# A change to a kernel

A Trainium2 kernel in raw Bass. Each change is traced through the code before it is run; then its result is given, and at the end why.

## The inputs

From the reference program:

~~~python
kernel_name = 'mk_audio_tower_d2_tok_aud1d256_r4_f2f723'
~~~

The reference program's inputs, by name, type and shape:

~~~text
x: float32 [16, 4096]
L0_attn_Wq: float32 [64, 256]
L0_attn_Wkv: float32 [64, 512]
L0_attn_Wout: float32 [256, 64]
L0_attn_bout: float32 [64]
L0_attn_Wg: float32 [64, 256]
L0_attn_bg: float32 [256]
L0_attn_lq1: float32 [16]
L0_attn_lk1: float32 [16]
L0_attn_lq2: float32 [16]
L0_attn_lk2: float32 [16]
L0_attn_ln_gamma: float32 [32]
L0_attn_ln_beta: float32 [32]
L0_ffn_Wr: float32 [64, 8]
L0_ffn_br: float32 [8]
L0_ffn_W1: float32 [8, 64, 128]
L0_ffn_b1: float32 [8, 128]
L0_ffn_W2: float32 [8, 128, 64]
L0_ffn_b2: float32 [8, 64]
L0_ffn_gamma: float32 [64]
L0_ffn_beta: float32 [64]
L1_attn_Wk: float32 [64, 64]
L1_attn_bk: float32 [64]
L1_attn_Wq: float32 [64, 64]
L1_attn_bq: float32 [64]
L1_attn_Wv: float32 [64, 64]
L1_attn_bv: float32 [64]
L1_attn_Wr: float32 [64, 64]
L1_attn_br: float32 [64]
L1_ffn_sW1: float32 [64, 64]
L1_ffn_sb1: float32 [64]
L1_ffn_sW2: float32 [64, 128]
L1_ffn_sb2: float32 [128]
L1_ffn_sW3: float32 [128, 64]
L1_ffn_sb3: float32 [64]
L1_ffn_eW1: float32 [4, 64, 128]
L1_ffn_eb1: float32 [4, 128]
L1_ffn_eW2: float32 [4, 128, 64]
L1_ffn_eb2: float32 [4, 64]
L1_ffn_eW3: float32 [4, 64, 64]
L1_ffn_eb3: float32 [4, 64]
L1_ffn_gW: float32 [64, 4]
L1_ffn_gb: float32 [4]
~~~

## The kernel

This version passes the check below. Parts that the changes do not touch are left out, as marked.

~~~python
import math
from contextlib import ExitStack
import numpy as np
import concourse.bass as bass
from concourse import mybir
F32 = mybir.dt.float32
BF16 = mybir.dt.bfloat16
ALU = mybir.AluOpType
ACT = mybir.ActivationFunctionType
AX = mybir.AxisListType
B = 16
L = 4096
# ... lines 13 to 25 left out
VH = 32
# ... lines 27 to 60 left out
    def link(self, instruction):
        self.step(instruction)
        self.wait()
def shape_constants():
# ... lines 65 to 97 left out
    average = np.kron(np.eye(128 // VH), np.full((VH, VH), 1.0 / VH)).astype(np.float32)
# ... lines 99 to 106 left out
def build_tower(nc, x, k64, wout, bout, bg, lq1, lk1, lq2, lk2, ln_gamma, ln_beta,
# ... lines 108 to 111 left out
    NQKVG = 4 * 256
    NW1 = NE * FH
    NM1 = D + ME * MH + ME
    NK64 = NQKVG + NW1 + NM1
    KQ = TILES // 4
    with ExitStack() as ctx:
# ... lines 118 to 140 left out
        WS = sb("WS", [128, 3, NK64], BF16)
        WF = sb("WF", [128, NK64])
# ... lines 143 to 151 left out
        consts_in = sem("consts_in"); ident_in = sem("ident_in"); windows_in = sem("windows_in"); weights_in = sem("weights_in")
# ... lines 153 to 170 left out
        q_taken = sem("q_taken"); k_taken = sem("k_taken"); q_second = sem("q_second"); k_second = sem("k_second"); v_copied = sem("v_copied")
        q_parts = sem("q_parts"); k_parts = sem("k_parts")
        q_written = sem("q_written"); k_written = sem("k_written")
        stacks_in = [sem("stacks_in_even"), sem("stacks_in_odd")]
        scores_done = sem("scores_done"); maxes_taken = sem("maxes_taken")
        max_parts = sem("max_parts"); max_turned = sem("max_turned"); max_copied = sem("max_copied")
        max_rows_in = [sem("max_rows_in_first"), sem("max_rows_in_second")]
        scoresT_done = sem("scoresT_done"); exps_ready = sem("exps_ready")
        quad_done = sem("quad_done"); inv_ready = sem("inv_ready"); quad_scaled = sem("quad_scaled")
        heads_out = sem("heads_out");
        squares_taken = sem("squares_taken"); var_done = sem("var_done"); hrstd_ready = sem("hrstd_ready")
        head_normed = sem("head_normed"); gated = sem("gated"); wout_done = sem("wout_done")
        h_updated = sem("h_updated"); act_chain2 = sem("act_chain2"); act_logs = sem("act_logs")
        max_chain = sem("max_chain"); ones_made = sem("ones_made"); late_weights = sem("late_weights")
        one = ExitStack()
        with one:
            def sa(name, shape, dt=F32):
                return one.enter_context(nc.sbuf_tensor(name, shape, dt))
            W = sa("W", [128, TILES, 32])
            SW = sa("SW", [128, KQ, TP])
            TX = sa("TX", [128, 2, KQ, TP])
            TP2 = sa("TP2", [128, 2, KQ, TP])
            TG = sa("TG", [128, 2, KQ, TP])
            SQ = sa("SQ", [128, TILES, D])
            MG = sa("MG", [128, TILES, BINS])
            MZ = sa("MZ", [128, TILES, BINS])
            ML = sa("ML", [128, TILES, BINS])
            XC = sa("XC", [128, TILES, D])
            XS = sa("XS", [128, TILES, 3 * D], BF16)
            WM8 = sa("WM8", [128, 8])
            values_centered = sem("values_centered"); weights_first = sem("weights_first")
            block = one.enter_context(nc.Block("front"))
            @block.sync
            def _(sp):
                sp.wait_ge(windows_zeroed, 1)
                def src(offset, n, width):
                    return bass.AP(tensor=x.tensor, offset=offset, ap=[[HOP, n], [L, B], [1, width]])
                tiles = W[:].rearrange("p (b j) s -> p j b s", j=2)
                for lo, hi in ((0, 112), (112, LAST)):
                    sp.dma_start(tiles[1 + lo:1 + hi, 0, :, 0:TAPS], src(HOP * (1 + lo) - 1, hi - lo, TAPS)).then_inc(windows_in, 16)
                    sp.dma_start(tiles[lo:hi, 1, :, 0:TAPS], src(HOP * (TP + lo) - 1, hi - lo, TAPS)).then_inc(windows_in, 16)
                sp.dma_start(tiles[0:1, 0, :, 1:TAPS], src(0, 1, TAPS - 1)).then_inc(windows_in, 16)
                sp.dma_start(tiles[0:1, 0, :, 0:1], src(0, 1, 1), allow_slow_non_contiguous=True).then_inc(windows_in, 16)
                for half in (0, 64):
                    sp.dma_start(WF[half:half + 64, :], k64).then_inc(weights_in, 16)
                sp.dma_start(WO[:], wout.rearrange("(g p) n -> p g n", g=2)).then_inc(small_in, 16)
                sp.dma_start(BO[:], bass.AP(tensor=bout.tensor, offset=0, ap=[[0, 128], [1, D]])).then_inc(small_in, 16)
                for n, v in enumerate((lq1, lk1, lq2, lk2)):
                    sp.dma_start(LV[:, n, :], bass.AP(tensor=v.tensor, offset=0, ap=[[0, 128], [1, DH]])).then_inc(small_in, 16)
            @block.scalar
            def _(act):
                nc.scalar.preload_act_table_set("natural_log_exp_and_others")
                act.dma_start(ident[:], c_ident).then_inc(ident_in, 16)
                act.dma_start(taps[:], c_taps).then_inc(consts_in, 16)
                act.dma_start(shift[:], c_shift).then_inc(consts_in, 16)
                act.dma_start(dft[:], c_dft).then_inc(consts_in, 16)
                act.dma_start(average[:], c_average).then_inc(consts_in, 16)
                act.dma_start(BG[:], bg.rearrange("(g p) -> p g", g=2), allow_slow_non_contiguous=True).then_inc(small_in, 16)
                for n, v in enumerate((ln_gamma, ln_beta)):
                    act.dma_start(GB[:, n:n + 1], bass.AP(tensor=v.tensor, offset=0, ap=[[0, 4], [1, VH], [1, 1]]), allow_slow_non_contiguous=True).then_inc(small_in, 16)
                chain = Chain(act, act_chain)
# ... lines 232 to 239 stand in the diff
                    part = (slice(None), u, slice(4 * n, 4 * n + 4), slice(None))
                    chain.step(nc.scalar.activation(TG[part], TX[part], ACT.Square, bias=bias[:, 0:1]))
# ... lines 242 to 247 stand in the diff
                nc.scalar.copy(WS[:, 0, NQKVG:NK64], WF[:, NQKVG:NK64]).then_inc(weights_first, 1)
                halves = [slice(0, B), slice(B, TILES)]
                for n in range(2):
                    act.wait_ge(power_ready, n + 1)
                    nc.scalar.activation(MG[:, halves[n], :], SQ[:, halves[n], 0:BINS], ACT.Sqrt).then_inc(magnitude_ready, 1)
                for n in range(2):
                    act.wait_ge(excess_ready, n + 1)
                    nc.scalar.activation(MZ[:, halves[n], :], MZ[:, halves[n], :], ACT.Sigmoid).then_inc(mask_ready, 1)
                nc.scalar.preload_act_table_set("natural_log_exp_and_others")
                for n in range(2):
                    part = (slice(None), halves[n], slice(None))
                    act.wait_ge(gap_ready, n + 1)
                    chain.link(nc.scalar.activation(ML[part], ML[part], ACT.Abs))
                    chain.link(nc.scalar.activation(ML[part], ML[part], ACT.Exp, scale=-1.0))
                    nc.scalar.activation(ML[part], ML[part], ACT.Ln, bias=bias[:, 3:4]).then_inc(log_ready, 1)
                act.wait_ge(lam_products, 2)
                nc.scalar.activation(LS[:, 2:4], LS[:, 0:2], ACT.Exp).then_inc(lam_exps, 1)
                for n in range(2):
                    part = (slice(None), halves[n], slice(None))
                    act.wait_ge(centered, n + 1)
                    nc.scalar.activation(SQ[part], XC[part], ACT.Square).then_inc(csq_ready, 1)
                for n in range(2):
                    act.wait_ge(var_ready, n + 1)
                    chain.link(nc.scalar.activation(st[:, 2, halves[n]], st[:, 1, halves[n]], ACT.Ln, scale=1.0 / D, bias=bias[:, 2:3]))
                    nc.scalar.activation(st[:, 3, halves[n]], st[:, 2, halves[n]], ACT.Exp, scale=-0.5).then_inc(rstd_ready, 1)
                for n in range(2):
                    act.wait_ge(normed, n + 1)
                    nc.scalar.copy(XS[:, halves[n], D:2 * D], XC[:, halves[n], :]).then_inc(x1_ready, 1)
                for n in range(2):
                    act.wait_ge(rest_ready, n + 1)
                    nc.scalar.copy(XS[:, halves[n], 0:D], XC[:, halves[n], :]).then_inc(x2_ready, 1)
                for k in range(4):
                    act.wait_ge(x_turned, k + 1)
                    nc.scalar.copy(XT[:, 0, 1024 * k:1024 * k + 1024], bank_bf16(k)).then_inc(xt0_copied, 1)
            @block.gpsimd
            def _(pool):
                nc.gpsimd.memset(W[:], 0.0).then_inc(windows_zeroed, 1)
                for n, value in enumerate((-0.7, 1.3, EPS, 1.0)):
                    m = nc.gpsimd.memset(bias[:, n:n + 1], value)
                m.then_inc(consts_made, 1)
                pool.wait_ge(ident_in, 16)
                nc.gpsimd.tensor_copy(identb[:], ident[:]).then_inc(consts_made, 1)
                chain = Chain(pool, pool_chain)
                pool.wait_ge(weights_first, 1)
                part = slice(0, NQKVG)
                chain.link(nc.gpsimd.tensor_tensor(WR[:, part], WF[:, part], WS[:, 0, part], ALU.subtract))
                chain.link(nc.gpsimd.tensor_copy(WS[:, 1, part], WR[:, part]))
                nc.gpsimd.tensor_tensor(WS[0:64, 2, part], WR[0:64, part], WS[0:64, 1, part], ALU.subtract).then_inc(weights_split, 1)
                pool.wait_ge(weights_split, 1)
                nc.gpsimd.tensor_copy(WS[64:128, 2, part], WS[64:128, 0, part]).then_inc(weights_split, 1)
                pool.wait_ge(weights_split, 2)
                pool.wait_ge(small_in, 16 * 9)
                chain.step(nc.gpsimd.tensor_scalar(GB[:, 2:4], GB[:, 0:2], 1.0 - LAMBDA_INIT, None, ALU.mult))
            @block.tensor
            def _(pe):
                pe.wait_ge(ident_in, 16); pe.wait_ge(consts_in, 64)
                pe.wait_ge(windows_in, 16 * 6)
                for q in range(KQ):
                    t = nc.tensor.transpose(PS[:, q // 4, 128 * (q % 4):128 * (q % 4) + 128], W[:, 4 * q:4 * q + 4, :], ident[:])
                    if q % 4 == 3:
                        t.then_inc(windows_turned, 1)
                for n in range(2):
                    pe.wait_ge(windows_copied, 2 if n else 1)
                    for u in range(2):
                        value, slope = ((2 + u, 4 + u), (6 + u, u))[n]
                        rhs = SW[:, 4 * n:4 * n + 4, :]
                        nc.tensor.matmul(PS[:, value, :], taps[:, u, :], rhs, start=True, stop=True)
                        nc.tensor.matmul(PS[:, slope, :], taps[:, 2 + u, :], rhs, start=True, stop=True).then_inc(interpolated, 1)
                for q in range(KQ):
                    for u in range(2):
                        pe.wait_ge(kernels_ready, 2 * (q // 4) + u + 1)
                        t = nc.tensor.matmul(PS[:, 2 + q // 2, 128 * (2 * (q % 2) + u):128 * (2 * (q % 2) + u) + 128],
                                             TX[:, u, q, :], dft[:], start=True, stop=True)
                    if q % 2:
                        t.then_inc(spectrum_done, 1)
                pe.wait_ge(consts_made, 2)
                for kind in range(2):
                    for k in range(4):
                        if k % 2 == 0:
                            pe.wait_ge((x2_ready, x_split)[kind], k // 2 + 1)
                        for t in range(8):
                            m = nc.tensor.transpose(bank_bf16(4 * kind + k)[:, 128 * t:128 * t + 128],
                                                    XS[:, 8 * k + t, D * kind:D * kind + 128], identb[:])
                        m.then_inc(x_turned, 1)
# ... lines 332 to 342 stand in the diff
                    value, slope = ((2 + u, 4 + u), (6 + u, u))[n]
                    part = (slice(None), u, slice(4 * n, 4 * n + 4), slice(None))
# ... lines 345 to 350 stand in the diff
                    nc.vector.tensor_tensor(TX[part], TP2[part], TG[part], ALU.add).then_inc(kernels_ready, 1)
                vec.wait_ge(small_in, 16 * 9)
                for n in range(2):
                    chain.link(nc.vector.tensor_tensor(LV[:, 2 * n, :], LV[:, 2 * n, :], LV[:, 2 * n + 1, :], ALU.mult))
                    nc.vector.tensor_reduce(LS[:, n:n + 1], LV[:, 2 * n, :], AX.X, ALU.add).then_inc(lam_products, 1)
                halves = [slice(0, B), slice(B, TILES)]
                for n in range(2):
                    vec.wait_ge(squares_ready, 2 * n + 2)
                    nc.vector.tensor_tensor(SQ[:, halves[n], 1:BINS - 1], SQ[:, halves[n], 1:BINS - 1], SQ[:, halves[n], BINS:D], ALU.add).then_inc(power_ready, 1)
                def peak(n):
                    return st[:, 0, halves[n]].unsqueeze(2).broadcast_to([128, B, BINS])
                for n in range(2):
                    vec.wait_ge(magnitude_ready, n + 1)
                    chain.link(nc.vector.tensor_reduce(st[:, 0, halves[n]], MG[:, halves[n], :], AX.X, ALU.max))
                    nc.vector.scalar_tensor_tensor(out=MZ[:, halves[n], :], in0=peak(n), scalar=-0.12, in1=MG[:, halves[n], :], op0=ALU.mult, op1=ALU.add).then_inc(excess_ready, 1)
                for n in range(2):
                    part = (slice(None), halves[n], slice(None))
                    vec.wait_ge(mask_ready, n + 1)
                    chain.link(nc.vector.tensor_tensor(MG[part], MG[part], MZ[part], ALU.mult))
                    nc.vector.scalar_tensor_tensor(out=ML[part], in0=peak(n), scalar=-0.9, in1=MG[part], op0=ALU.mult, op1=ALU.add).then_inc(gap_ready, 1)
                    chain.step(nc.vector.scalar_tensor_tensor(out=MZ[part], in0=peak(n), scalar=0.9, in1=MG[part], op0=ALU.mult, op1=ALU.min))
                chain.wait()
                for n in range(2):
                    vec.wait_ge(log_ready, n + 1)
                    chain.step(nc.vector.tensor_tensor(H[:, halves[n], 0:BINS], MZ[:, halves[n], :], ML[:, halves[n], :], ALU.subtract))
                    chain.link(nc.vector.tensor_tensor(H[:, halves[n], BINS:D], MZ[:, halves[n], BINS - 2:0:-1], ML[:, halves[n], BINS - 2:0:-1], ALU.subtract))
                    chain.link(nc.vector.tensor_reduce(st[:, 0, halves[n]], H[:, halves[n], :], AX.X, ALU.add))
                    nc.vector.scalar_tensor_tensor(out=XC[:, halves[n], :], in0=st[:, 0, halves[n]].unsqueeze(2).broadcast_to([128, B, D]), scalar=-1.0 / D,
                                                   in1=H[:, halves[n], :], op0=ALU.mult, op1=ALU.add).then_inc(centered, 1)
                for n in range(2):
                    vec.wait_ge(csq_ready, n + 1)
                    nc.vector.tensor_reduce(st[:, 1, halves[n]], SQ[:, halves[n], :], AX.X, ALU.add).then_inc(var_ready, 1)
                for n in range(2):
                    vec.wait_ge(rstd_ready, n + 1)
                    nc.vector.tensor_tensor(XC[:, halves[n], :], XC[:, halves[n], :], st[:, 3, halves[n]].unsqueeze(2).broadcast_to([128, B, D]), ALU.mult).then_inc(normed, 1)
                for n in range(2):
                    part = (slice(None), halves[n], slice(None))
                    vec.wait_ge(x1_ready, n + 1)
                    nc.vector.tensor_tensor(XC[part], XC[part], XS[:, halves[n], D:2 * D], ALU.subtract).then_inc(rest_ready, 1)
                for n in range(2):
                    part = (slice(None), halves[n], slice(None))
                    vec.wait_ge(x2_ready, n + 1)
                    nc.vector.tensor_tensor(XS[:, halves[n], 2 * D:3 * D], XC[part], XS[:, halves[n], 0:D], ALU.subtract).then_inc(x_split, 1)
                vec.wait_ge(lam_exps, 1)
                chain.link(nc.vector.tensor_tensor(LS[:, 4:5], LS[:, 3:4], LS[:, 2:3], ALU.subtract))
                chain.link(nc.vector.tensor_scalar(LS[:, 5:6], LS[:, 4:5], -LAMBDA_INIT, None, ALU.add))
                for k in range(4):
                    vec.wait_ge(x_turned, 4 + k + 1)
                    nc.vector.tensor_copy(XT[:, 1, 1024 * k:1024 * k + 1024], bank_bf16(4 + k)).then_inc(xt1_copied, 1)
        with ExitStack() as two:
            def sa(name, shape, dt=F32):
                return two.enter_context(nc.sbuf_tensor(name, shape, dt))
            QP = [sa(f"QP{p}", [128, 2, 3, 2, NTP], BF16) for p in range(2)]
            QR = sa("QR", [128, 2, 2, NTP])
            QS = [sa(f"QS{p}", [STACK + MAXROWS, SH, NTP], BF16) for p in range(2)]
            KS = [sa(f"KS{p}", [STACK + MAXROWS, SH, NTP], BF16) for p in range(2)]
            NM = sa("NM", [128, SH, 2])
            NP = sa("NP", [128, 2, 2, 3, SH // 2], BF16)
            NR = sa("NR", [128, 2, SH // 2])
            MT = [sa(f"MT{g}", [3 * SH // 2, 2, TP], BF16) for g in range(2)]
            EX = [sa(f"EX{p}", [128, 4, 2, NTP]) for p in range(2)]
            V = [sa(f"V{p}", [128, 2, 8 * VH]) for p in range(2)]
            ones = sa("ones", [128, VH])
# ... lines 414 to 429 left out
            class Signal:
                def __init__(self, i, c):
                    self.n = i * 2 + c if not isinstance(i, int) or i else c
                    self.p = c % 2
                    self.pair = i + c // 2 if not isinstance(i, int) or i or c >= 2 else 0
                    self.i, self.c = i, c
                def next(self, k):
                    return Signal(self.i, self.c + k)
# ... lines 438 to 440 left out
            def upto(value, most=B):
                return min(value, most) if isinstance(value, int) else value
            def schedule(eng, prologue, step, epilogue):
                prologue()
                step(Signal(0, 0), True, True, False)
                step(Signal(0, 1), True, True, True)
                with eng.Fori(0, B // 2 - 2) as i:
                    step(Signal(i, 2), True, True, True)
                    step(Signal(i, 3), True, True, True)
                step(Signal(0, B - 2), False, True, True)
                step(Signal(0, B - 1), False, False, True)
                epilogue()
            def left(eng, ops, t, which, taken, ready):
                eng.wait_ge(taken, t.n + 1)
                ops.tensor_tensor(QR[:, which], QR[:, which], QP[t.p][:, which, 0], ALU.subtract).then_inc(ready, 1)
            def third(eng, ops, t, which, second, ready):
                eng.wait_ge(second, t.n + 1)
                ops.tensor_tensor(QP[t.p][:, which, 2], QR[:, which], QP[t.p][:, which, 1], ALU.subtract).then_inc(ready, 1)
            def split(eng, ops, t):
                left(eng, ops, t, 0, q_taken, q_left)
                left(eng, ops, t, 1, k_taken, k_left)
                third(eng, ops, t, 0, q_second, q_parts)
                third(eng, ops, t, 1, k_second, k_parts)
            def split_keys_first(eng, ops, t):
                left(eng, ops, t, 1, k_taken, k_left)
                left(eng, ops, t, 0, q_taken, q_left)
                third(eng, ops, t, 1, k_second, k_parts)
                third(eng, ops, t, 0, q_second, q_parts)
            block = two.enter_context(nc.Block("attention"))
            @block.sync
            def _(sp):
                part = 2 * DH * 8 * NTP
                rows = 8 * NTP
                def park(t):
                    q_sc, k_sc = scratch[t.p, 0], scratch[t.p, 1]
                    for h in range(2):
                        wait_apart(sp, stack_in[t.p][h], t.pair * 96, sp_passed)
                    def queries():
                        sp.wait_ge(q_parts, t.n + 1)
                        sp.dma_start(q_sc.rearrange("s g d h t -> (d h) (s g) t"), QP[t.p][:, 0].rearrange("p s g t -> p (s g) t")).then_inc(q_written, 16)
                    def keys():
                        sp.wait_ge(k_parts, t.n + 1)
                        sp.dma_start(k_sc.rearrange("s g d h t -> (d h) (s g) t"), QP[t.p][:, 1].rearrange("p s g t -> p (s g) t")).then_inc(k_written, 16)
                    if isinstance(t.n, int) and t.n < 2:
                        queries()
                        keys()
                    else:
                        keys()
                        queries()
                def stack(t, g):
                    wait_apart(sp, q_written, (t.n + 1) * 16, sp_passed)
                    wait_apart(sp, k_written, (t.n + 1) * 16, sp_passed)
                    wait_apart(sp, scoresT_done, (t.n - 2) * 16 + 8 * (g + 1), sp_passed)
                    heads = slice(8 * g, 8 * g + 8)
                    q0, k0 = scratch[t.p, 0, 0, g].offset, scratch[t.p, 1, 0, g].offset
                    for dst, base, first, reps, pstep, at in ((QS, q0, 0, 3, 0, 0), (QS, q0, 1, 2, 0, 3), (QS, q0, 2, 1, 0, 5),
                                                              (KS, k0, 0, 3, part, 0), (KS, k0, 0, 2, part, 3), (KS, k0, 0, 1, part, 5)):
                        src = bass.AP(tensor=scratch.tensor, offset=base + first * part, ap=[[rows, DH], [pstep, reps], [1, rows]])
                        sp.dma_start(dst[t.p][DH * at:DH * (at + reps), heads, :], src).then_inc(stack_in[t.p][g], 16)
                def max_rows(t, g):
# ... lines 501 to 511 stand in the diff
                        park(b.next(2))
                        stack(b.next(2), 0)
                    if nxt:
                        max_rows(b.next(1), 0)
                    if front:
                        stack(b.next(2), 1)
                schedule(sp, prologue, step, lambda: None)
            @block.tensor
            def _(pe):
                def project_q(t):
                    after(pe, max_copied, t.n * 2 - 2)
                    after(pe, q_taken, t.n)
                    for m in range(2):
                        for s in range(3):
                            mm = nc.tensor.matmul(PS[:, 7, NTP * m:NTP * m + NTP], WS[:, s, 128 * m:128 * m + 128],
                                                  XT[:, s // 2, bass.ds(t.n * NTP, NTP)], start=(s == 0), stop=(s == 2))
                    mm.then_inc(q_done, 1)
                def project_k(t):
                    after(pe, h_updated, t.n - 3)
                    after(pe, k_taken, t.n)
                    for m in range(2):
                        for s in range(3):
                            mm = nc.tensor.matmul(PS[:, 6, NTP * m:NTP * m + NTP], WS[:, s, 256 + 128 * m:384 + 128 * m],
                                                  XT[:, s // 2, bass.ds(t.n * NTP, NTP)], start=(s == 0), stop=(s == 2))
                    mm.then_inc(k_done, 1)
                def project_v(t):
                    pe.wait_ge(q_taken, upto(t.n + 2))
                    after(pe, max_copied, t.n * 2)
                    for j in range(2):
                        for s in range(3):
                            mm = nc.tensor.matmul(PS[:, 7, 256 * j:256 * j + 256], XT[:, s // 2, bass.ds(t.n * NTP + TP * j, TP)],
                                                  WS[:, s, 512:768], start=(s == 0), stop=(s == 2))
                    mm.then_inc(v_done, 1)
                def turn_maxes(t, g):
                    if g == 0:
                        pe.wait_ge(v_copied, t.n + 1)
                    else:
                        pe.wait_ge(max_copied, t.n * 2 + 1)
                    wait_apart(pe, max_parts, t.n * 2 + (g + 1), pe_passed)
                    for j in range(2):
                        tr = nc.tensor.transpose(bank_bf16(7)[0:3 * HALF, TP * j:TP * j + TP], NP[:, g, j].rearrange("p s h -> p (s h)"), identb[:])
                    tr.then_inc(max_turned, 1)
                def head_variance(t):
                    pe.wait_ge(k_taken, upto(t.n + 4))
                    after(pe, h_updated, t.n)
                    pe.wait_ge(squares_taken, t.n + 1)
                    for g in range(2):
                        mm = nc.tensor.matmul(PS[:, 6, NTP * g:NTP * g + NTP], average[:], OQ[:, g, :], start=True, stop=True)
                    mm.then_inc(var_done, 1)
                def project_out(t):
                    pe.wait_ge(hrstd_ready, t.n + 1)
                    pe.wait_ge(gated, t.n + 1)
                    for j in range(2):
                        for g in range(2):
                            mm = nc.tensor.matmul(PS[:, 6, D * j:D * j + D], U[:, g, TP * j:TP * j + TP], WO[:, g, :], start=(g == 0), stop=(g == 1))
                    mm.then_inc(wout_done, 1)
                def scores(t, s):
                    if s % 8 == 0:
                        pe.wait_ge(stack_in[t.p][s // 8], t.pair * 96 + 96)
                    after(pe, maxes_taken, t.n * 16 + (s - 1))
# ... lines 572 to 581 left out
                def values(t, q, piece):
# ... lines 583 to 589 left out
                    for c in range(4):
                        head = 4 * (q // 2) + c
                        w = V[t.p][0:rows, j, VH * head:VH * head + VH] if half == 0 else ones[0:rows, :]
# ... lines 593 to 595 left out
                def prologue():
                    for c in range(2):
                        project_q(Signal(0, c))
                        project_k(Signal(0, c))
                    for n in range(GATES):
                        if n >= GATES_AHEAD:
                            for s in range(2 * (n - GATES_AHEAD), 2 * (n - GATES_AHEAD) + 2):
                                scores(Signal(0, 0), s)
                        after(pe, gates_used, n + 1 - GATE_BANKS)
                        half, part, bank = gate_place(n)
                        for s in range(3):
                            mm = nc.tensor.matmul(bank, WS[:, s, 768 + 128 * half:896 + 128 * half], XT[:, s // 2, part], start=(s == 0), stop=(s == 2))
                        mm.then_inc(gates_done, 1)
                        if n == GATES_AHEAD + 3:
                            project_v(Signal(0, 0))
                        if n == GATES_AHEAD + 4:
                            pe.wait_ge(ones_made, 3)
                            turn_maxes(Signal(0, 0), 0)
                    for s in range(2 * (GATES - GATES_AHEAD), SH):
                        scores(Signal(0, 0), s)
# ... lines 616 to 641 left out
                def epilogue():
                    last = Signal(0, B - 1)
# ... lines 644 to 649 left out
            def _(act):
# ... lines 651 to 695 left out
                def prologue():
                    for c in range(2):
                        q_take(Signal(0, c))
                        k_take(Signal(0, c))
                        second(Signal(0, c), 0, q_left, q_second)
                        second(Signal(0, c), 1, k_left, k_second)
                    for n in range(GATES):
# ... lines 703 to 705 left out
                        if n == GATES_AHEAD + 3:
                            v_copy(Signal(0, 0))
                        if n == GATES_AHEAD + 4:
                            max_copy(Signal(0, 0), 0)
# ... lines 710 to 739 left out
                def epilogue():
                    last = Signal(0, B - 1)
# ... lines 742 to 747 left out
            def _(vec):
# ... lines 749 to 760 left out
                def take_max(t, s):
                    vec.wait_ge(scores_done, t.n * 16 + (s + 1))
                    nc.vector.tensor_reduce(NM[:, s, :], PS[:, s % 2, :].rearrange("p (j k) -> p j k", j=2)[:, :, 0:NT], AX.X, ALU.max, negate=True).then_inc(maxes_taken, 1)
# ... lines 764 to 788 left out
                def prologue():
                    split(vec, nc.vector, Signal(0, 0))
                    split(vec, nc.vector, Signal(0, 1))
                    for g in range(2):
                        for s in range(HALF * g, HALF * g + HALF):
                            take_max(Signal(0, 0), s)
                        split_max(Signal(0, 0), g)
# ... lines 796 to 815 left out
                def epilogue():
                    last = Signal(0, B - 1)
# ... lines 818 to 823 left out
            def _(pool):
# ... lines 825 to 828 left out
                def add_bout():
                    for n in range(4):
                        h = H[:, 8 * n:8 * n + 8, :]
                        nc.gpsimd.tensor_tensor(h, h, BO[:].unsqueeze(1).broadcast_to([128, 8, D]), ALU.add).then_inc(bout_added, 1)
                def split_later_weights(pieces):
                    width = (NK64 - NQKVG) // 4
                    for n in pieces:
                        last = Chain(pool, late_weights, 4 * n)
                        part = slice(NQKVG + width * n, NQKVG + width * n + width)
                        last.link(nc.gpsimd.tensor_tensor(WR[:, part], WF[:, part], WS[:, 0, part], ALU.subtract))
                        last.link(nc.gpsimd.tensor_copy(WS[:, 1, part], WR[:, part]))
                        last.link(nc.gpsimd.tensor_tensor(WS[0:64, 2, part], WR[0:64, part], WS[0:64, 1, part], ALU.subtract))
                        last.link(nc.gpsimd.tensor_copy(WS[64:128, 2, part], WS[64:128, 0, part]))
# ... lines 842 to 857 left out
                schedule(pool, prologue, step, lambda: join(Signal(0, B - 1), 1))
# ... lines 859 to 878 left out
        def across(column, width):
            return column.unsqueeze(2).broadcast_to([128, QT, width])
        class Norm:
# ... lines 882 to 886 left out
            def vector(self, before=None):
                src, dst = self.src, self.dst
                chain = Chain(nc.vector, self.chain)
                for n in range(QUARTERS):
                    if before is not None:
                        before(n)
                    chain.link(nc.vector.tensor_reduce(st[:, 0, quarter(n)], src[:, quarter(n), :], AX.X, ALU.add))
                    nc.vector.scalar_tensor_tensor(out=dst[:, quarter(n), :], in0=across(st[:, 0, quarter(n)], D), scalar=-1.0 / D,
                                                   in1=src[:, quarter(n), :], op0=ALU.mult, op1=ALU.add).then_inc(self.centered, 1)
                for n in range(QUARTERS):
                    nc.vector.wait_ge(self.squared, n + 1)
                    nc.vector.tensor_reduce(st[:, 1, quarter(n)], SQ2[:, quarter(n), :], AX.X, ALU.add).then_inc(self.summed, 1)
# ... lines 899 to 901 left out
            def vector_center(self, n):
                src, dst = self.src, self.dst
                chain = Chain(nc.vector, self.chain, n)
                chain.link(nc.vector.tensor_reduce(st[:, 0, quarter(n)], src[:, quarter(n), :], AX.X, ALU.add))
                nc.vector.scalar_tensor_tensor(out=dst[:, quarter(n), :], in0=across(st[:, 0, quarter(n)], D), scalar=-1.0 / D,
                                               in1=src[:, quarter(n), :], op0=ALU.mult, op1=ALU.add).then_inc(self.centered, 1)
            def vector_sum(self, n):
                nc.vector.wait_ge(self.squared, n + 1)
                nc.vector.tensor_reduce(st[:, 1, quarter(n)], SQ2[:, quarter(n), :], AX.X, ALU.add).then_inc(self.summed, 1)
# ... lines 911 to 931 left out
        class Turn:
# ... lines 933 to 949 left out
            def scalar_first(self, normed, n):
                nc.scalar.wait_ge(normed, n + 1)
                nc.scalar.copy(XS2[:, quarter(n), D:2 * D], self.src[:, quarter(n), :]).then_inc(self.first, 1)
            def scalar_second(self, n):
                nc.scalar.wait_ge(self.left, n + 1)
                nc.scalar.copy(XS2[:, quarter(n), 0:D], self.rest[:, quarter(n), :]).then_inc(self.second, 1)
# ... lines 956 to 960 left out
            def scalar_copies(self, quarters=range(QUARTERS), bank=None):
                for n in quarters:
                    nc.scalar.wait_ge(self.turned[0], n + 1)
                    nc.scalar.copy(XT[:, 0, 1024 * n:1024 * n + 1024], bank_bf16(n if bank is None else bank)).then_inc(self.copied0, 1)
# ... lines 965 to 993 left out
        with nc.Block("routing") as blk:
# ... lines 995 to 1054 left out
            def _(vec):
# ... lines 1056 to 1063 left out
                c.link(v.tensor_reduce(RC[:, 0:1], R[:, 0, :], AX.X, ALU.max))
                v.tensor_scalar(R[:, 1, :], R[:, 0, :], RC[:, 0:1], None, ALU.subtract).then_inc(logits_shifted, 1)
                vec.wait_ge(weights_exp, 1)
                c.link(v.tensor_reduce(RC[:, 1:2], R[:, 2, :], AX.X, ALU.add))
# ... lines 1068 to 1074 left out
                c.link(v.tensor_reduce(RC[:, 4:5], R[:, 9, :], AX.X, ALU.max))
# ... lines 1076 to 1078 left out
                c.link(v.tensor_reduce(RC[:, 5:6], R[:, 5, :], AX.X, ALU.add))
# ... lines 1080 to 1082 left out
                others = w.unsqueeze(1).broadcast_to([B, NE, NE])
                own = w.unsqueeze(2).broadcast_to([B, NE, NE])
# ... lines 1085 to 1089 left out
                c.link(v.tensor_reduce(R[:, 14, :], RQ[:, 0], AX.X, ALU.add))
                c.step(v.tensor_scalar(R[:, 10, :], R[:, 14, :], 0.0, None, ALU.is_equal))
                c.link(v.tensor_scalar(R[:, 11, :], R[:, 14, :], 1.0, None, ALU.is_equal))
                for s in range(2):
                    c.link(v.tensor_tensor(R[:, 15, :], R[:, 10 + s, :], w, ALU.mult))
                    c.link(v.tensor_reduce(RC[:, 6 + s:7 + s], R[:, 15, :], AX.X, ALU.add))
# ... lines 1096 to 1105 left out
                for s in range(2):
                    c.step(v.tensor_scalar(R4[:, :, s], diag, RC[:, 10 + s:11 + s], None, ALU.mult))
                    c.link(v.tensor_tensor(R[:, 15, :], R[:, 10 + s, :], numbers, ALU.mult))
                    c.link(v.tensor_reduce(RC[:, 12:13], R[:, 15, :], AX.X, ALU.add))
# ... lines 1110 to 1116 left out
                v.tensor_tensor(BE[:], B2[:].unsqueeze(1).broadcast_to([NE, B, D]), OT[:, 2, :].unsqueeze(2).broadcast_to([NE, B, D]), ALU.mult).then_inc(one_hots_copied, 1)
# ... lines 1118 to 1130 left out
        with ExitStack() as three:
# ... lines 1132 to 1149 left out
            def pick(eng, copy, passed, s, n, w):
# ... lines 1151 to 1153 left out
                copy(P1[:, w, s], WS[:, :, bass.ds(e * FH + NQKVG, FH)]).then_inc(picked[s], 1)
                copy(P2[:, w, s, :], W2[:, bass.ds(e, 1), :].rearrange("p e d -> p (e d)")).then_inc(picked[s], 1)
            beta_added = sem("beta_added")
            with nc.Block("ffn") as blk:
                @blk.gpsimd
                def _(pool):
                    for n in range(QUARTERS):
                        h = H[:, quarter(n), :]
                        nc.gpsimd.tensor_tensor(h, h, GA[:, 1, :].unsqueeze(1).broadcast_to([128, QT, D]), ALU.add).then_inc(beta_added, 1)
# ... lines 1163 to 1186 left out
                def _(act):
# ... lines 1188 to 1193 left out
                    def step(n, c):
                        gelu(n + 1, (c + 1) % 2)
                        if c < B - PICKS + 1:
                            pick(act, nc.scalar.copy, act_passed, 1, n + PICKS - 1, (c + PICKS - 1) % PICKS)
                    for n in range(PICKS - 1):
                        pick(act, nc.scalar.copy, act_passed, 1, n, n)
# ... lines 1200 to 1224 left out
        M1 = NQKVG + NW1
# ... lines 1226 to 1231 left out
        with ExitStack() as four:
# ... lines 1233 to 1288 left out
            with nc.Block("linear_attention_and_experts") as blk:
# ... lines 1290 to 1389 left out
                def _(pe):
# ... lines 1391 to 1437 left out
                    def logits(q):
                        pe.wait_ge(mturn.copied0, q + 1)
                        pe.wait_ge(mturn.copied1, q + 1)
                        for t in range(QT * q, QT * q + QT):
                            for s in range(3):
                                mm = nc.tensor.matmul(PS[:, 7, ME * t:ME * t + ME], XT[:, s // 2, TP * t:TP * t + TP], WS[:, s, GATE:GATE + ME], start=(s == 0), stop=(s == 2))
# ... lines 1444 to 1446 left out
                    def first(n):
                        for g in range(GROUPS):
# ... lines 1449 to 1453 left out
                            for s in range(3):
                                mm = nc.tensor.matmul(place(g), WS[:, s, column:column + 128], XT[:, s // 2, bass.ds(n * NTP, NTP)], start=(s == 0), stop=(s == 2))
# ... lines 1456 to 1532 left out
                def _(act):
# ... lines 1534 to 1545 left out
                    def copy_turned(n):
                        act.wait_ge(qf_turned, n + 1)
                        after(act, context_done, n)
                        nc.scalar.copy(KT[:, 0, :], PS[:, 3, 0:128])
                        nc.scalar.copy(KT[0:LAST, 1, :], PS[0:LAST, 3, 128:256]).then_inc(kt_copied, 1)
                        after(act, agg_done, n)
                        nc.scalar.copy(QF[:], PS[:, 3, NTP:2 * NTP]).then_inc(qf_copied, 1)
                    def copy_attended(n):
                        act.wait_ge(agg_done, n + 1)
                        after(act, proj_done, n)
                        nc.scalar.copy(AG[:], PS[:, 6, 0:NTP]).then_inc(agg_copied, 1)
# ... lines 1557 to 1649 left out
                def _(vec):
                    onorm.vector()
                    def add_ffn(n):
                        xr = XR[:, quarter(n), :]
                        vec.wait_ge(onorm.done, n + 1)
                        nc.vector.tensor_tensor(xr, xr, GA[:, 0, :].unsqueeze(1).broadcast_to([128, QT, D]), ALU.mult).then_inc(gamma_times, 1)
# ... lines 1656 to 1662 left out
                    def queries(n):
# ... lines 1664 to 1666 left out
                        qchain.link(nc.vector.tensor_tensor(QB[:], half, AR[:, 0, :].unsqueeze(1).broadcast_to([128, 2, 128]), ALU.add))
                        groups = QB[:].rearrange("p j (g k) -> p (j g) k", k=LK)
                        qchain.link(nc.vector.tensor_reduce(QM[:, 0, :], groups, AX.X, ALU.max))
                        nc.vector.tensor_tensor(groups, groups, QM[:, 0, :].unsqueeze(2).broadcast_to([128, 32, LK]), ALU.subtract).then_inc(qshift_ready, 1)
                    def divide_queries(n):
                        vec.wait_ge(qexp_ready, n + 1)
                        egroups = QE[n % 2][:].rearrange("p j (g k) -> p (j g) k", k=LK)
                        qchain.link(nc.vector.tensor_reduce(QM[:, 1, :], egroups, AX.X, ALU.add))
                        qchain.link(nc.vector.reciprocal(QM[:, 2, :], QM[:, 1, :]))
                        nc.vector.tensor_tensor(egroups, egroups, QM[:, 2, :].unsqueeze(2).broadcast_to([128, 32, LK]), ALU.mult).then_inc(qsoft_ready, 1)
                    def keys(n):
# ... lines 1678 to 1680 left out
                        ychain.link(nc.vector.tensor_reduce(KM[:, 0:1], PS[:, 0, NTP * p:NTP * p + NT], AX.X, ALU.max))
                        ychain.link(nc.vector.tensor_tensor(KM[:, 0:1], KM[:, 0:1], AB[:, 0:1], ALU.add))
                        nc.vector.tensor_tensor(KM[:, 4 + p:5 + p], AB[:, 0:1], KM[:, 0:1], ALU.subtract).then_inc(kmax_ready, 1)
                    def values(n):
# ... lines 1685 to 1687 left out
                        nc.vector.tensor_tensor(VT[n % 2][:], half, AR[:, 1, :].unsqueeze(1).broadcast_to([128, 2, 128]), ALU.add).then_inc(vt_ready, 1)
# ... lines 1689 to 1702 left out
                    def take_logits(q):
# ... lines 1704 to 1706 left out
                        v.tensor_tensor(ZL[:, tiles], z, GBB[:].unsqueeze(1).broadcast_to([128, QT, ME]), ALU.add).then_inc(logits_taken, 1)
                    def gates_first(q0, q1):
# ... lines 1709 to 1711 left out
                        c.link(v.tensor_reduce(GS[:, 0, tiles], ZL[:, tiles], AX.X, ALU.max))
                        v.tensor_tensor(ZL[:, tiles], ZL[:, tiles], GS[:, 0, tiles].unsqueeze(2).broadcast_to([128, nt, ME]), ALU.subtract).then_inc(gates_shifted, 1)
                    def gates_ranks(q0, q1, turn):
# ... lines 1715 to 1718 left out
                        c.link(v.tensor_reduce(GS[:, 0, tiles], g1, AX.X, ALU.add))
                        c.link(v.reciprocal(GS[:, 1, tiles], GS[:, 0, tiles]))
                        c.link(v.tensor_tensor(g1, g1, GS[:, 1, tiles].unsqueeze(2).broadcast_to([128, nt, ME]), ALU.mult))
                        others = g1.unsqueeze(2).broadcast_to([128, nt, ME, ME])
                        own = g1.unsqueeze(3).broadcast_to([128, nt, ME, ME])
                        earlier = RT[:, EARLIER4:EARLIER4 + ME * ME].rearrange("p (e j) -> p e j", e=ME).unsqueeze(1).broadcast_to([128, nt, ME, ME])
# ... lines 1725 to 1729 left out
                        c.link(v.tensor_reduce(g2, qa, AX.X, ALU.add))
                        for s in range(2):
                            c.link(v.scalar_tensor_tensor(out=GQ[:, 0, tiles, 0, :], in0=g2, scalar=float(s), in1=g1, op0=ALU.is_equal, op1=ALU.mult))
                            c.link(v.tensor_reduce(GS[:, 1 + s, tiles], GQ[:, 0, tiles, 0, :], AX.X, ALU.add))
                        v.tensor_tensor(GS[:, 3, tiles], GS[:, 2, tiles], GS[:, 1, tiles], ALU.subtract).then_inc(gates_gap, 1)
                    def gates_weights(q0, q1, turn):
# ... lines 1736 to 1742 left out
                        for s in range(2):
                            c.link(v.scalar_tensor_tensor(out=GQ[:, s, tiles, 0, :], in0=g2, scalar=float(s), in1=GS[:, 1 + s, tiles].unsqueeze(2).broadcast_to([128, nt, ME]), op0=ALU.is_equal, op1=ALU.mult))
                        c.link(v.tensor_tensor(G5[:, tiles, 0:ME], GQ[:, 0, tiles, 0, :], GQ[:, 1, tiles, 0, :], ALU.add))
                    def combine(n):
# ... lines 1747 to 1749 left out
                        nc.vector.tensor_tensor(WM[:], y, G5[:, bass.ds(n * 2, 2), :].unsqueeze(3).broadcast_to([128, 2, GROUPS, D]), ALU.mult).then_inc(weighted, 1)
                        vec.wait_ge(weighted, n + 1)
                        nc.vector.tensor_reduce(MO[:], WM[:].rearrange("p j e f -> p j f e"), AX.X, ALU.add).then_inc(sum_chain, 1)
# ... lines 1753 to 1834 left out
    for to, name in (("wout", "Wout"), ("bout", "bout"), ("bg", "bg"), ("lq1", "lq1"), ("lk1", "lk1"), ("lq2", "lq2"),
                     ("lk2", "lk2"), ("ln_gamma", "ln_gamma"), ("ln_beta", "ln_beta")):
# ... lines 1837 to 1849 left out
~~~

## The check

Each version is built for the chip and then run in the instruction-level simulator with its race detector on. The run must end, and the outputs must be finite and agree with the reference within bounds. A version can fail by a data race, a semaphore race, a deadlock, NaN or inf, wrong values, a read of memory that it has not written, or a refusal by the build. The simulator fills memory that was never written with NaN and refuses most reads of bytes that still belong to an earlier tile. The race detector takes semaphore waits and drains, with what follows from them, as order. Queue order serves between TensorE's matmuls and transposes, except in the row-tile case below; on another engine it does not order a compute instruction's write after an earlier compute instruction's read, whatever the distance. It also counts as data races, when nothing orders them, two engines on one PSUM bank and 32-partition quadrant, reads included; two matmuls from different row tiles of one tiling mode into one bank and quadrant; and two Pool instructions in which different Q7 cores both read or both write the same 16 partitions, the cores being counted from each operand's start partition. A wait on an engine's compute instruction covers its earlier compute instructions. Most reads of SBUF or PSUM bytes last written under another tensor's name are refused, padding included.

## Change 1, to the kernel above

~~~diff
--- before.py
+++ after.py
@@ -232,8 +232,6 @@
                 for k in range(2):
                     act.wait_ge(windows_turned, k + 1)
                     nc.scalar.copy(SW[:, 4 * k:4 * k + 4, :], PS[:, k, :].rearrange("p (q t) -> p q t", q=4)).then_inc(windows_copied, 1)
-                act.wait_ge(values_centered, 1)
-                nc.scalar.copy(WS[:, 0, 0:NQKVG], WF[:, 0:NQKVG]).then_inc(weights_first, 1)
                 act.wait_ge(consts_made, 1)
                 for s, (n, u) in enumerate(((0, 0), (0, 1), (1, 0), (1, 1))):
                     act.wait_ge(points_ready, s + 1)
@@ -242,6 +240,9 @@
                     chain.step(nc.scalar.activation(TP2[part], TX[part], ACT.Square, bias=bias[:, 1:2]))
                     chain.wait()
                     nc.scalar.activation(TG[part], TG[part], ACT.Exp, scale=-0.5).then_inc(terms_ready, 1)
+                    if s == 1:
+                        act.wait_ge(values_centered, 1)
+                        nc.scalar.copy(WS[:, 0, 0:NQKVG], WF[:, 0:NQKVG]).then_inc(weights_first, 1)
                 for k in range(4):
                     act.wait_ge(spectrum_done, k + 1)
                     nc.scalar.activation(SQ[:, 8 * k:8 * k + 8, :], PS[:, 2 + k, :].rearrange("p (t f) -> p t f", t=8), ACT.Square).then_inc(squares_ready, 1)
@@ -332,11 +333,6 @@
             @block.vector
             def _(vec):
                 chain = Chain(vec, vec_chain)
-                vec.wait_ge(weights_in, 32)
-                heads = WF[:, 2 * 256:3 * 256].rearrange("p (h v) -> p h v", v=VH)
-                chain.link(nc.vector.tensor_reduce(WM8[:], heads, AX.X, ALU.add))
-                nc.vector.scalar_tensor_tensor(out=heads, in0=WM8[:].unsqueeze(2).broadcast_to([128, 8, VH]), scalar=-1.0 / VH,
-                                               in1=heads, op0=ALU.mult, op1=ALU.add).then_inc(values_centered, 1)
                 vec.wait_ge(consts_in, 64)
                 sh = shift[:].unsqueeze(1).broadcast_to([128, 4, TP])
                 for s, (n, u) in enumerate(((0, 0), (0, 1), (1, 0), (1, 1))):
@@ -345,6 +341,12 @@
                     vec.wait_ge(interpolated, s + 1)
                     chain.link(nc.vector.tensor_tensor(TP2[part], PS[:, slope, :].rearrange("p (q t) -> p q t", q=4), sh, ALU.mult))
                     nc.vector.tensor_tensor(TX[part], PS[:, value, :].rearrange("p (q t) -> p q t", q=4), TP2[part], ALU.add).then_inc(points_ready, 1)
+                    if s == 1:
+                        vec.wait_ge(weights_in, 32)
+                        heads = WF[:, 2 * 256:3 * 256].rearrange("p (h v) -> p h v", v=VH)
+                        chain.link(nc.vector.tensor_reduce(WM8[:], heads, AX.X, ALU.add))
+                        nc.vector.scalar_tensor_tensor(out=heads, in0=WM8[:].unsqueeze(2).broadcast_to([128, 8, VH]), scalar=-1.0 / VH,
+                                                       in1=heads, op0=ALU.mult, op1=ALU.add).then_inc(values_centered, 1)
                 for s, (n, u) in enumerate(((0, 0), (0, 1), (1, 0), (1, 1))):
                     part = (slice(None), u, slice(4 * n, 4 * n + 4), slice(None))
                     vec.wait_ge(terms_ready, s + 1)
@@ -501,11 +503,13 @@
                     sp.wait_ge(max_copied, t.n * 2 + (g + 1))
                     sp.dma_start(QS[t.p][STACK:STACK + MAXROWS, HALF * g:HALF * g + HALF, :], MT[g][:].rearrange("h j t -> h (j t)")).then_inc(max_rows_in[g], 16)
                 def prologue():
-                    for c in range(2):
-                        park(Signal(0, c))
-                        for g in range(2):
-                            stack(Signal(0, c), g)
+                    park(Signal(0, 0))
+                    stack(Signal(0, 0), 0)
+                    park(Signal(0, 1))
+                    stack(Signal(0, 0), 1)
+                    stack(Signal(0, 1), 0)
                     max_rows(Signal(0, 0), 0)
+                    stack(Signal(0, 1), 1)
                 def step(b, front, nxt, tail):
                     max_rows(b, 1)
                     if front:
~~~

### Trace

1. The hunks, in order.
 - Hunk 1 (front, scalar) removes the wait on `values_centered` and the copy `WS[:, 0, 0:NQKVG]` from `WF`, with its `weights_first` increment, from before the `points_ready` loop.
 - Hunk 2 puts that pair inside the loop, after the `terms_ready` increment of s = 1.
 - Hunk 3 (front, vector) removes the `weights_in` wait, the reduce into `WM8` and the in-place centering of `WF[:, 512:768]` from the top.
 - Hunk 4 puts them after the `points_ready` increment of s = 1.
 - Hunk 5 (attention, sync prologue) changes park0, stack(0,0), stack(0,1), park1, stack(1,0), stack(1,1), max_rows(0,0) into park0, stack(0,0), park1, stack(0,1), stack(1,0), max_rows(0,0), stack(1,1). It touches `scratch`, `QP`, `QS`, `KS`, `MT`, `q_written`, `k_written`, `stack_in` and `max_rows_in`.

2. Can the front block lock up? Scalar copies `SW` twice, giving `windows_copied` = 2 with no dependence on the weights. PE then issues n = 0 and n = 1, and `interpolated` reaches 4. Vector emits `points_ready` 1 and 2, then waits `weights_in` ≥ 32. That value comes from the two halves of `for half in (0, 64)`, which sync issues after nothing but `windows_zeroed` and its window DMAs. Vector then raises `values_centered`. Scalar does s = 0 and s = 1 with `points_ready` 1 and 2, and only then waits `values_centered` ≥ 1. Vector reaches that increment without needing `terms_ready`, whose waits stand in its second loop. For s = 2 scalar needs `points_ready` 3, which vector gives after the centering. No cycle forms.

3. Are the bytes of `WF` and `WS` still ordered? `WF[:, 512:768]` is read by the reduce and rewritten by the `scalar_tensor_tensor`, with `chain.link` between them. The link waits on the reduce, so it covers both the read of `heads` and the write of `WM8`. Scalar's copy waits `values_centered`. Pool waits `weights_first` ≥ 1 before it reads `WF` and `WS[:, 0]` over 0:1024. The second incrementer, `WS[:, 0, NQKVG:NK64]` after the squares, still comes later on the same scalar queue, so value 1 still means the first copy. That second copy has its `weights_in` order through the `values_centered` wait, which remains ahead of it. The later weights are split by Pool in the attention block.

4. Does a removed wait leave a front access uncovered? Each `TP2`, `TX` and `TG` access has its own `points_ready`, `terms_ready`, `kernels_ready`, `interpolated` or chain wait. The scalar copies out of banks 0 and 1 are covered for PE's slope matmuls (u = 0 and 1 at n = 1) by `windows_copied` ≥ 2. The moved operations touch SBUF only, so no PSUM bank gains an accessor. PE's spectrum writes to banks 2 to 5 follow `kernels_ready`. The first such wait is for 1, produced after `terms_ready` 1, which vector reaches only after it has issued all four points reads. For banks 4 and 5 PE also needs `kernels_ready` 3 and 4. Vector's reads of banks 2 to 5 for s = 0 and 1 precede `points_ready` 1 and 2. The s = 0 and s = 1 adds are earlier vector instructions than the kernel increments, which a wait on vector covers.

5. Do chain counts or Python names shift? The vector chain has one link per s and one for the weights. They are now issued as s0, s1, weights, s2, s3, each counted in issue order on one object. `part` is not rebound by the inserted blocks, and `heads` in the vector function is not used later. The inserted scalar copy is a plain Copy between Square and Exp activations. The Trainium skill (ScalarE: Activation LUTs) states that copy is filler in every set, so the active table still serves.

6. Sync prologue: can park1 before stack(0,1) starve PE? Park1 needs `q_parts` ≥ 2 and `k_parts` ≥ 2. Vector does `split(0)` then `split(1)` before any `take_max`. Those need `q_taken`, `k_taken`, `q_second` and `k_second` of 2 from scalar's first loop, which in turn needs PE's `project_q(1)` and `project_k(1)`. These come before the gates and before any `scores`. Nothing in that path waits on `stack_in[0][1]`, so park1 is reached.

7. Can max_rows(0,0) before stack(1,1) starve anything? It waits `max_copied` ≥ 1. Scalar gives that at n = GATES_AHEAD + 4 after `turn_maxes(0,0)`. By then PE has issued scores s = 0 to 9, so it needs `stack_in[0][0]` and `stack_in[0][1]` at 96. Both stack(0,0) and stack(0,1) stand ahead of max_rows in the new order. `max_parts` ≥ 1 needs only s = 0 to 7. PE's printed prologue runs scores for signal 0 only, so stack(1,1), feeding s = 8 of signal 1, is not needed to reach `max_copied` 1. Some prologue and step lines of PE and scalar are left out. The printed lines show no need for it earlier.

8. `q_written` and `k_written` shared by two DMAs: can stack(0,1) pass on a mixture? It waits for 16 while park1's DMAs may be raising the counts towards 32. The DMA page of the Trainium skill warns that two DMAs in flight on one semaphore can fill each other's count. Here stack(0,0) has already waited for both at 16 on the same sequencer before park1 issues, so park0 has landed in full and the second wait is already met by it. No partial sum can decide it. Stack(1,0) and stack(1,1) wait for 32, the sum of everything issued. Step 0's park(2) comes after those waits, so the counts again never mix.

9. DRAM and `QP` conflicts. Park1 writes `scratch[1]` from `QP1`, while stack(0,1) reads `scratch[0]`, so the parities are disjoint. The first rewrite of `scratch[0]` is park(2), which waits `stack_in[0][0]` and `stack_in[0][1]` at pair 1 × 96 = 96. That covers stack(0,1)'s six DMAs (6 × 16 = 96) wherever it was issued.

10. `QS` and `KS` conflicts. max_rows(0,0) writes rows STACK onward of `QS0`, heads 0 to 7. The stacks write rows 0 to 6·DH of each tensor, and stack(1,1) writes parity 1, heads 8 to 15. There is no shared destination with max_rows, assuming STACK is the 6·DH rows already used. For the first two signals the `scoresT_done` thresholds are −24 + 8g + 8 − 0, a wrong form. The correction is in the next step.

11. Correct thresholds: (t.n − 2)·16 + 8(g + 1) gives −24, −16, −8 and 0 for (0,0), (0,1), (1,0) and (1,1). All are at or below zero, so the new order never asks for progress not yet made. The bodies of `wait_apart` and `after` are left out. Its calls in the prologue are the same in number, and those on `q_written` and on `k_written` still have nondecreasing thresholds: 16, 16, 32, 32.

12. Does the join with the step change? Step 0 begins with `max_rows(b, 1)`, then park(2), stack(2,0), `max_rows(1,0)`, stack(2,1). The prologue's tail is now stack(1,0), max_rows(0,0), stack(1,1), the same pattern one signal earlier. Each `stack_in[p][g]` still receives 96 per pair, and `max_rows_in[0]` its first 16 once.

13. Weighing. The riskiest new access is stack(0,1)'s read of `scratch[0]` with park1's increments in flight. It is closed by stack(0,0)'s `wait_apart(sp, q_written, (t.n + 1) * 16, sp_passed)` and its `k_written` twin, which precede park1 on the same sequencer. The front moves are closed by `values_centered` and `weights_first`. No fault was found. The remaining doubt lies in the omitted helper `wait_apart` and the omitted step lines. The forecast is a pass.

Verdict before the run: it passes the check (chance of passing: 91 in 100).

### Result

The version passed the check. It also gave the right result on a Trainium2 chip.

## Why change 1 passed

A near version failed with a semaphore race:

~~~text
SemaphoreRace: SP (I-439) waits for semaphore $154 q_written >= 16, which can be met by SP (I-431) (incremented it to 16) and also by SP (I-435) (incremented it to 32): on hardware the wait may pass after either.
~~~

From that version to this one:

~~~diff
--- before.py
+++ after.py
@@ -505,6 +505,6 @@
                 def prologue():
                     park(Signal(0, 0))
+                    stack(Signal(0, 0), 0)
                     park(Signal(0, 1))
-                    stack(Signal(0, 0), 0)
                     stack(Signal(0, 0), 1)
                     stack(Signal(0, 1), 0)
~~~

The change could most easily have broken on `q_written` and `k_written`, because each is shared by the DMAs of both `park` calls. In the new prologue `stack(Signal(0, 0), 0)` stands before `park(Signal(0, 1))`. Its `wait_apart(sp, q_written, (t.n + 1) * 16, sp_passed)` and its `k_written` twin ask for 16 while only the first park has been issued, so only its increments can meet them.

The near version had both parks first. Its message says SP's wait for `q_written >= 16` can be met by I-431 (to 16) or I-435 (to 32). These are likely the query DMAs of the two parks, and I-439 likely the wait of `stack(Signal(0, 0), 0)`. The moved line is the whole difference.

In the passing order `stack(Signal(0, 0), 1)` still calls `wait_apart` for 16 after the second park, but SP has already passed 16, so that wait, if the left-out `wait_apart` issues it again, decides nothing. The rule comes from the message. The Trainium skill's DMA page gives the hardware side: partial completions of two DMAs in flight can fill one count.

The front moves hold because vector reaches the `values_centered` increment without any `terms_ready`, and scalar's and Pool's uses still follow `values_centered` and `weights_first`.

The trace in hindsight. The forecast was right. Step 8 decided it: the first stack has waited for 16 on both semaphores before the second park issues, which is exactly what the near version lacked.

Step 10 is false in "−24 + 8g + 8 − 0": the thresholds (t.n − 2)·16 + 8(g + 1) are −24, −16, −8 and 0, as step 11 gives.

Steps 7 and 10 infer the left-out values of HALF and STACK, and steps 8 and 11 rest on the left-out body of `wait_apart`. The pass settles for the checker that the repeated wait for 16 and the left-out step lines do no harm. The chip run gave the right result.

To carry over. When DMA issues and waits are reordered on a queue, two DMAs raise one semaphore and a wait asks for the lower count, check that this count has been waited for before the second DMA is issued; a repeat of that wait afterwards then decides nothing.
